# A change to a kernel

A Trainium2 kernel in raw Bass. Each change is traced through the code before it is run; then its result is given, and at the end why.

## The inputs

From the reference program:

~~~python
kernel_name = 'mk_recurrent_d2_jaxref_r8_9a9610'
~~~

The reference program's inputs, by name, type and shape:

~~~text
L0_attn_x: float32 [8, 512, 128]
L0_attn_W_dq: float32 [64, 128]
L0_attn_W_uq: float32 [128, 64]
L0_attn_W_dkv: float32 [64, 128]
L0_attn_W_uk: float32 [128, 64]
L0_attn_W_uv: float32 [128, 64]
L0_attn_W_o: float32 [128, 128]
L0_ffn_w1: float32 [8, 128, 64]
L0_ffn_b1: float32 [8, 64]
L0_ffn_w2: float32 [8, 64, 128]
L0_ffn_b2: float32 [8, 128]
L0_ffn_centroids: float32 [8, 128]
L0_ffn_w_route: float32 [8, 128]
L1_attn_Wk: float32 [64, 128]
L1_attn_bk: float32 [64]
L1_attn_Wv: float32 [128, 128]
L1_attn_bv: float32 [128]
L1_attn_Wq: float32 [64, 128]
L1_attn_bq: float32 [64]
L1_attn_gamma: float32 [128]
L1_attn_beta: float32 [128]
L1_ffn_weight: float32 [128, 128]
~~~

## The kernel

This version passes the check below. Parts that the changes do not touch are left out, as marked.

~~~python
from contextlib import ExitStack
import concourse.bass as bass
from concourse import mybir
ALU = mybir.AluOpType
ACT = mybir.ActivationFunctionType
F32 = mybir.dt.float32
BF16 = mybir.dt.bfloat16
AX_X = mybir.AxisListType.X
P = 128
HEADS, HD = 16, 8
EXPERTS, HID = 8, 64
DS = 64
VK = 128 + DS
LR = 0.01
LN_EPS = 1e-5
NORM_EPS = 1e-12
# ... lines 17 to 25 stand in the diff
UNITS = 10
ONES = 1 + 0x3F80 / 2 ** 23
LEVELS = 7
SQ = 32
# ... lines 30 to 32 left out
A_LOGIT, A_GT, A_M0, A_H, A_V = 3, 4, 5, 9, 13
# ... lines 34 to 44 left out
    return 17 + 3 * (c - 1)
def c0_u(c):
    return 15 if c == 0 else 18 + 3 * (c - 1)
def c0_s(c):
# ... lines 49 to 59 stand in the diff
}
LAST_PLAN = {
    (0, 0): ["last:zero_state", "c_y2"], (0, 1): ["c_r3"], (0, 2): ["gb0", "ln2_stats", "c_u3"], (0, 3): ["c_y3"], (0, 4): ["gb1"],
    (0, 5): ["ln2_norm", "c_out"], (0, 6): ["pv0", "gb2"], (0, 8): ["gb3"], (0, 9): ["pv1", "c_xn2t", "ln3_stats"],
# ... lines 64 to 70 left out
    (5, 5): ["c_u1", "last:c_ffn"], (5, 6): ["c_y1", "last:lev_a1"], (5, 7): ["c_r2", "last:lev_d1"], (5, 8): ["c_u2", "last:lev_a2"],
    (5, 9): ["prev:c_y2", "last:lev_d2"], (6, 0): ["prev:c_r3", "last:lev_a3"], (6, 1): ["prev:c_u3", "last:lev_d3", "last:lev_a4"],
    (6, 2): ["prev:c_y3", "last:lev_d4"], (6, 3): ["prev:c_out", "last:lev_a5"], (6, 4): ["last:lev_d5"], (6, 5): ["last:lev_a6"],
    (6, 6): ["last:lev_d6"], (6, 7): ["last:c_u0"], (6, 8): ["last:c_y0"], (6, 9): ["last:c_r1"], (7, 0): ["last:c_u1", "last:c_y1"],
# ... lines 75 to 82 stand in the diff
class SecondLayer:
    TILES3, TILES2 = 10, 5
    def __init__(self, tiles3, tiles2, vk, squares, small, banks):
        (self.xn2, self.hn, self.kq, up, self.invT, squares4, blocks,
# ... lines 87 to 97 left out
class Seq:
    def __init__(self, c):
        self.c, self.parity = c, c % 2
    def count(self, per, k):
        return self.c * per + k
# ... lines 103 to 108 stand in the diff
        return n - 3
    return n
def after(eng, sem, value):
    if value > 0:
        eng.wait_ge(sem, value)
def two_layers(nc, x_in, W_dq, W_uq, W_dkv, W_uk, W_uv, W_o, w1_in, b1_in, w2_in, b2_in, cent_in, route_in,
               Wk_in, bk_in, Wv_in, bv_in, Wq_in, bq_in, gamma_in, beta_in, sign_in, out):
    SEQS, TOK, D = x_in.shape
# ... lines 117 to 119 left out
    NC = EXPERTS * HID // P
    assert D == P and NT == 4 and SEQS == SEQUENCES and NC == 4
    with ExitStack() as ctx:
        def sb(name, shape, dt=F32):
            return ctx.enter_context(nc.sbuf_tensor(name, shape, dt))
# ... lines 125 to 128 left out
        ps_s = psum("ps_s", [P, 2, 512])
        ps_e = psum("ps_e", [P, 2, 512])
        ps_v = psum("ps_v", [P, 512])
        ps_a = psum("ps_a", [P, 512])
# ... lines 133 to 139 stand in the diff
        low_sq = sb("low_sq", [P, SQ])
        up_sq = sb("up_sq", [P, IN_SQUARE, SQ])
        strict = sb("strict", [P, P])
# ... lines 143 to 148 stand in the diff
        uqT = sb("uqT", [QL, P])
        oT = sb("oT", [P, P])
        wqeT = sb("wqeT", [P, P])
        keffT = sb("keffT", [KVL, P])
        veff = sb("veff", [KVL, P])
        w_q = sb("w_q", [P, P])
        w_k = sb("w_k", [P, P])
# ... lines 156 to 158 left out
        cent_ss = sb("cent_ss", [EXPERTS, 1])
        cent_sq = sb("cent_sq", [EXPERTS, P])
        cent_rn = sb("cent_rn", [EXPERTS, 2])
# ... lines 162 to 179 left out
        qst = [sb(f"qst{p}", [P, HEADS, TOK], BF16) for p in range(2)]
        kst = [sb(f"kst{p}", [P, HEADS, TOK], BF16) for p in range(2)]
# ... lines 182 to 190 left out
        rn = sb("rn", [P, NT])
        parts = [sb(n, [P, PARTS, TOK], BF16) for n in ("qparts", "kparts")]
# ... lines 193 to 225 left out
        small = [[None] + [sb(f"last_{n}{m}", [P, NT] + shape) for m in (1, 2)]
                 for n, shape in (("stats", [6]), ("mv", [2]), ("vare", []), ("rstd", []))]
        last = SecondLayer([t.rearrange("p a (x d) -> p (a x) d", d=P) for t in done[:SecondLayer.TILES3]],
                           [t.rearrange("p a c -> p (a c)") for t in done[SecondLayer.TILES3:SecondLayer.TILES3 + SecondLayer.TILES2]],
# ... lines 230 to 239 stand in the diff
        ss_ready ssm_ready rn_ready hi_ready mid_ready parts_ready
        cos_ready top_ready keep_ready dlt_ready ex_ready gm_ready gsum_ready grec_ready gate_ready
        ghi_ready grest_ready gmid_ready gparts_ready gelu_ready tg_ready
        nm_ready mhi_ready mrest_ready mmid_ready mparts_ready
        rden_ready attg_ready x1_ready
        diag_ready dtmp_ready inv1_ready invt_ready pair_ready blocks_ready tf_ready syg_ready out_ready""".split()
        S = {n: sem(n) for n in names}
        second_names = """c0_filled c0_emptied c1_filled c1_emptied stats1 stats2 mv1 mv2 var1 var2 rstd1 rstd2 norm1 norm2
        diag_ready dtmp_ready inv1_ready invt_ready pair_ready blocks_ready tf_ready syg_ready out_ready stored""".split()
        body.S = S
        last.S = {n: sem("last_" + n) for n in second_names}
# ... lines 251 to 253 left out
        def half(t, lv, a):
            return t[:, :, :].rearrange("p i (n a w) -> p i n a w", a=2, w=1 << lv)[:, :, :, a, :]
        def half_bank(bank, lv, a):
            return bank[:, :].rearrange("p (i n a w) -> p i n a w", i=NT, a=2, w=1 << lv)[:, :, :, a, :]
        def bcast(ap, axis, n):
            ap = ap.unsqueeze(axis)
# ... lines 260 to 266 stand in the diff
                        if step < GROUPS:
                            unit(cur, nxt, step, u)
                        for name in plan.get((step, u), []):
                            of = second if name in PLAN_SECOND else nxt if name in PLAN_NEXT else \
                                cur if name in PLAN_CURRENT or name.startswith("last:") else \
                                older if name in PLAN_OLDER else prev
                            name = name.removeprefix("last:").removeprefix("prev:")
                            if of is not None and name in pieces:
                                if name in ("pv0", "pv1"):
                                    pieces[name](of, step)
                                elif name in ("pv2", "yt"):
                                    pieces[name](of, step - 1)
# ... lines 279 to 288 stand in the diff
                iteration(*(seqs[t - behind] if t >= behind else None for behind in range(5)))
            iteration(None, *seqs[:SEQS - 5:-1])
            iteration(None, None, *seqs[:SEQS - 4:-1], plan=LAST_PLAN)
        x_view = x_in.rearrange("b (i p) d -> b p i d", p=P)
# ... lines 293 to 309 left out
        def _(sp):
            sp.dma_start(xn[:, :, :], x_view[0]).then_inc(S["x_loaded"], 16)
            for dst, src in first_loads:
                sp.dma_start(dst, src).then_inc(S["first_loaded"], 16)
            for dst, src in loads:
                sp.dma_start(dst, src).then_inc(S["loaded"], 16)
# ... lines 316 to 321 stand in the diff
                after(sp, S["x1_ready"], b.count(1, 0))
                sp.dma_start(x_res[:, :, :], dram(x_view, b)).then_inc(S["res_loaded"], 16)
# ... lines 324 to 373 stand in the diff
            sp.wait_ge(last.S["stored"], 16)
        @block.gpsimd
        def _(pool):
            g = nc.gpsimd
            steps = [0]
            def chain(ins):
                steps[0] += 1
                ins.then_inc(S["mask_step"], 1)
                pool.wait_ge(S["mask_step"], steps[0])
            chain(g.memset(b2f[:, :], 0.0))
            chain(g.memset(vecs[:, :], 0.0))
            chain(g.memset(vkrow[:, :], 0.0))
            g.memset(halfpow[:, :], -0.5).then_inc(S["small_zeroed"], 1)
            chain(g.memset(ident[:, :], 0.0))
            chain(g.affine_select(out=ident[:, :], in_=ident[:, :], compare_op=ALU.not_equal, fill=1.0, base=0,
# ... lines 389 to 410 stand in the diff
            chain(g.memset(cand[:, :, :, :], -3e38))
# ... lines 412 to 417 stand in the diff
                    chain(g.memset(vaug[:, :, odd:HEADS:FILLS, FW * odd + HD:FW * odd + HD + 1], 1.0))
                chain(g.memset(pick[:, :, :], 0.0))
                for r in range(PARTS):
                    chain(g.affine_select(out=pick[:, :, :].rearrange("p c (a f) -> p c a f", a=2),
                                          in_=pick[:, :, :].rearrange("p c (a f) -> p c a f", a=2),
                                          compare_op=ALU.not_equal, fill=1.0, base=-EXPERTS * r,
                                          pattern=[[-2, NC], [-1, 2], [0, HID]], channel_multiplier=1))
                chain(g.memset(strict[:, :], 1.0))
                chain(g.affine_select(out=strict[:, :], in_=strict[:, :], compare_op=ALU.is_gt, fill=0.0, base=0,
                                      pattern=[[1, P]], channel_multiplier=-1))
# ... lines 428 to 431 left out
                chain(g.affine_select(out=low, in_=low, compare_op=ALU.is_equal, fill=0.0, base=-1,
                                      pattern=[[-2, P // 2]], channel_multiplier=1))
# ... lines 434 to 438 left out
                for lv in range(1, IN_SQUARE + 1):
# ... lines 440 to 443 left out
                    chain(g.affine_select(out=second, in_=second, compare_op=ALU.is_ge, fill=0.0, base=0,
                                          pattern=[[-2 * w, nb], [0, w]], channel_multiplier=1))
                    chain(g.affine_select(out=second, in_=second, compare_op=ALU.is_ge, fill=0.0, base=w - 1,
                                          pattern=[[2 * w, nb], [0, w]], channel_multiplier=-1))
# ... lines 448 to 452 left out
                pool.sem_inc(S["masks_ready"], 1)
            def ln_rstd(n, b):
                r, o = second_layer(b) if n else (body, b)
                pool.wait_ge(r.S[f"mv{n}"], o.count(NT, NT))
# ... lines 457 to 462 stand in the diff
                pool.wait_ge(S["mid_ready"], b.count(2, n + 1))
                g.tensor_tensor(parts[n][:, 2, :], rest[n], parts[n][:, 1, :], ALU.subtract).then_inc(S["parts_ready"], 1)
            def token_norms(b):
                pool.wait_ge(S["ss_ready"], b.count(NT, NT))
                g.tensor_scalar(ssm[:, :], ss[:, :], NORM_EPS * NORM_EPS, None, ALU.max).then_inc(S["ssm_ready"], 1)
                pool.wait_ge(S["ssm_ready"], b.count(1, 1))
                after(pool, S["cos_ready"], b.count(1, 0))
                g.tensor_tensor(rn[:, :], ssm[:, :], halfpow[:, :], ALU.pow).then_inc(S["rn_ready"], 1)
            def gates(b):
# ... lines 472 to 474 left out
                g.tensor_copy(rows(0), bcast(gate[:, :, :], 2, PARTS)).then_inc(S["ghi_ready"], 1)
                pool.wait_ge(S["ghi_ready"], b.count(1, 1))
                g.tensor_tensor(grest[:, :, :], gate[:, :, :], gparts[:, :, 0, 0:EXPERTS], ALU.subtract).then_inc(S["grest_ready"], 1)
                pool.wait_ge(S["grest_ready"], b.count(1, 1))
                g.tensor_copy(rows(1), bcast(grest[:, :, :], 2, PARTS)).then_inc(S["gmid_ready"], 1)
                pool.wait_ge(S["gmid_ready"], b.count(1, 1))
                g.tensor_tensor(rows(2), bcast(grest[:, :, :], 2, PARTS), rows(1), ALU.subtract).then_inc(S["gparts_ready"], 1)
            def m_parts(b, half):
                H = HALF_HEADS
                pool.wait_ge(S["nm_ready"], b.count(2, half + 1))
                if half or b.c > 0:
                    pool.wait_ge(S["a_filled"], b.count(A_FILLS, a_number(b, (A_M1 - A_FILLS, A_M0)[half]) + 1))
                g.tensor_copy(mparts[:, :, 0, 0:H], nm[:, :, :]).then_inc(S["mhi_ready"], 1)
                pool.wait_ge(S["mhi_ready"], b.count(2, half + 1))
                g.tensor_tensor(nmrest[:, :, :], nm[:, :, :], mparts[:, :, 0, 0:H], ALU.subtract).then_inc(S["mrest_ready"], 1)
                pool.wait_ge(S["mrest_ready"], b.count(2, half + 1))
                g.tensor_copy(mparts[:, :, 1, 0:H], nmrest[:, :, :]).then_inc(S["mmid_ready"], 1)
                pool.wait_ge(S["mmid_ready"], b.count(2, half + 1))
                g.tensor_tensor(mparts[:, :, 2, 0:H], nmrest[:, :, :], mparts[:, :, 1, 0:H], ALU.subtract).then_inc(S["mparts_ready"], 1)
            def x1_piece(b):
# ... lines 495 to 498 left out
                pool.wait_ge(S["res_loaded"], b.count(16, 16))
                after(pool, S["out_ready"], b.count(1, -1))
                g.tensor_tensor(x1[p][:, :, :], x_res[:, :, :], att[:, :, :], ALU.add).then_inc(S["x1_ready"], 1)
            def c_gram(b):
                r, o = second_layer(b)
                pool.wait_ge(r.S["diag_ready"], o.count(P // SQ, P // SQ))
                g.tensor_tensor(r.a_sq, r.diag, bcast(low_sq[:, :], 1, NT), ALU.mult).then_inc(r.S["dtmp_ready"], 1)
                pool.wait_ge(r.S["dtmp_ready"], o.count(1, 1))
                g.tensor_tensor(r.inv_sq, bcast(eye_sq[:, :], 1, NT), r.a_sq, ALU.subtract).then_inc(r.S["inv1_ready"], 1)
                g.tensor_tensor(r.pair_up[:, 0, :, :], r.diag, bcast(up_sq[:, 0, :], 1, NT), ALU.mult).then_inc(r.S["pair_ready"], 1)
# ... lines 509 to 511 left out
            def c_out(b):
# ... lines 513 to 517 left out
                after(pool, r.S["stored"], o.count(16, 0))
                g.tensor_tensor(r.out_sb[:, :, :], x1[b.parity][:, :, :], r.syg[:, :, :], ALU.add).then_inc(r.S["out_ready"], 1)
            def zero_state(b):
                pool.wait_ge(S["e_filled"], b.count(GROUPS * UNITS, 0))
# ... lines 522 to 531 stand in the diff
            pe.wait_ge(S["const_ready"], 1)
            pe.wait_ge(S["first_loaded"], FIRST_LOADED)
            done = [0]
            def prep(ins):
                done[0] += 1
                ins.then_inc(S["prep_pe"], 1)
            def ready(n):
                pe.wait_ge(S["prep_out"], n)
# ... lines 540 to 548 left out
            ready(7)
            prep(mm(ps_a[:, 0:P], nat["dkv"][:, :], keffT[:, :], start=True, stop=True))
            ready(8)
# ... lines 552 to 558 stand in the diff
                prep(tr(ps_s[:, 0, 0:P], nat["wv"][:, :], ident[:, :]))
                prep(tr(ps_s[:, 1, 0:P], nat["sg"][:, :], ident[:, :]))
                prep(mm(ps_e[:, 0, 0:VK], ones_row[:, :], vkrow[:, :], start=True, stop=True))
                ready(17)
                prep(tr(ps_e[:, 1, 0:2 * EXPERTS], rw[:, :], ident[0:2 * EXPERTS, 0:2 * EXPERTS]))
# ... lines 564 to 570 stand in the diff
                r, o = second_layer(b)
                after(pe, r.S["c0_emptied"], o.count(C0_FILLS, n))
            def c1_fill(b, n):
                r, o = second_layer(b)
                after(pe, r.S["c1_emptied"], o.count(C1_FILLS, n))
            def tok(i):
                return slice(i * P, (i + 1) * P)
            def xnt(b):
# ... lines 579 to 583 left out
            def qk(b, n):
                a_fill(b, A_Q + n)
                mm(ps_a[:, :], (w_q, w_k)[n][:, :], xnT[b.parity][:, :], start=True, stop=True).then_inc(S["a_filled"], 1)
# ... lines 587 to 591 left out
            def logits(b):
# ... lines 593 to 596 left out
            def gt(b):
# ... lines 598 to 607 left out
            def gb(b, c):
                a_fill(b, A_GB + c)
                mm(ps_a[:, :], pick[:, c, :], gT[:, :], start=True, stop=True).then_inc(S["a_filled"], 1)
            def out_piece(b):
                a_fill(b, A_OUT)
                pe.wait_ge(S["b2_ready"], PARTS)
                for i in range(NT):
                    for c in range(NC):
                        mm(ps_a[:, tok(i)], hid[:, c, tok(i)], w2s[:, c, :], start=(i == 0 and c == 0), stop=False,
                           skip_group_check=True)
                    last = mm(ps_a[:, tok(i)], gT[:, tok(i)], b2s[:, :], start=False, stop=True, skip_group_check=True)
                last.then_inc(S["a_filled"], 1)
            def m_rows(b, half):
                a_fill(b, (A_M0, A_M1)[half])
                pe.wait_ge(S["mparts_ready"], b.count(2, half + 1))
# ... lines 623 to 626 left out
            def unit(cur, nxt, grp, u):
# ... lines 628 to 631 left out
            def e_unit(b, grp, u):
                q, k = qst[b.parity], kst[b.parity]
                bank = u % 2
                after(pe, S["e_emptied"], b.count(GROUPS * UNITS, UNITS * grp + u - 1))
                if grp % 2 == 0 and u == 0:
                    pe.wait_ge(S["mrow_loaded"], b.count(32, 8 * grp + 16))
# ... lines 638 to 641 left out
                else:
                    step = 384 if u < 8 else 256
                    diag = ps_e[:, bank, :].rearrange("p (a c) -> p a c", c=P)[:, 0:step // P + 1:step // P, :]
# ... lines 645 to 651 stand in the diff
                q, k = qst[b.parity], kst[b.parity]
# ... lines 653 to 670 stand in the diff
                    after(pe, S["v_emptied"], b.count(2 * FILLS, 2 * (grp // FILLS)))
                    if grp == 0:
                        pe.wait_ge(S["v_ready"], b.count(1, 1))
                        pe.wait_ge(S["a_emptied"], b.count(A_FILLS, a_number(b, A_V) + 1))
                pe.wait_ge(S["e_emptied"], b.count(GROUPS * UNITS, UNITS * grp + (4, 8, 10)[piece]))
# ... lines 676 to 682 left out
            def yt(b, grp):
                if grp % FILLS < FILLS - 1:
                    return
                pe.wait_ge(S["v_emptied"], b.count(2 * FILLS, 2 * (grp // FILLS) + 1))
# ... lines 687 to 703 left out
            def c_kt(b):
# ... lines 705 to 707 left out
                mm(r.ps_c0[:, :], wkT[:, :], r.hT[:, :], start=True, stop=True).then_inc(r.S["c0_filled"], 1)
            def c_qt(b):
                r, o = second_layer(b)
                c1_fill(b, C1_QT)
                mm(r.ps_c1[:, :], wqT[:, :], r.hT[:, :], start=True, stop=True).then_inc(r.S["c1_filled"], 1)
# ... lines 713 to 740 left out
            def lev_a(b, lv):
# ... lines 742 to 751 left out
                else:
                    pe.wait_ge(r.S["blocks_ready"], blocks_moved(b))
                    for i in range(NT):
                        last = mm(r.ps_c0[H:P, H * i:H * i + H], r.gram[0:H, i, H:P], r.inv_lo[0:H, i, :], start=True, stop=True,
                                  skip_group_check=True)
# ... lines 757 to 760 left out
            def lev_d(b, lv):
# ... lines 762 to 774 left out
                else:
                    for i in range(NT):
                        last = mm(r.ps_c1[0:H, H * i:H * i + H], r.a_hi[H:P, i, :], r.invT[H:P, i, H:P], start=True, stop=True,
                                  skip_group_check=True)
# ... lines 779 to 785 left out
            def c_r(b, c):
                r, o = second_layer(b)
                c0_fill(b, c0_r(c))
                mm(r.ps_c0[:, 0:P], r.kT[:, tok(c)], r.state[:, :], start=True, stop=True).then_inc(r.S["c0_filled"], 1)
# ... lines 790 to 797 left out
            def c_y(b, c):
# ... lines 799 to 807 left out
                else:
                    mm(r.ps_c0[:, 0:P], r.vk[:, c, VK - P:VK], r.u_sb[:, :], start=True, stop=True).then_inc(r.S["c0_filled"], 1)
            pieces = {"xnt": xnt, "q": lambda b: qk(b, 0), "k": lambda b: qk(b, 1), "v": v, "logits": logits, "gt": gt,
# ... lines 811 to 824 left out
        def _(act):
            af = nc.scalar.activation
            copy = nc.scalar.copy
            sqrt_hd = float(HD) ** 0.5
            act.wait_ge(S["first_loaded"], FIRST_LOADED)
            af(cent_sq[:, :], nat["cent"][:, :], ACT.Square, accum_out=cent_ss[:, :]).then_inc(S["cent_ss_ready"], 1)
# ... lines 831 to 850 stand in the diff
                prep(9, wvk[:, P:P + DS], ps_c0[:, 0:DS])
                prep(10, wqT[:, DS:P], ps_c1[:, 0:DS])
                prep(11, vecT[:, :], ps_v[:, 0:NC + 4])
                act.wait_ge(S["prep_out"], 12)
                nc.scalar.mul(bq_lr[:, :], vecT[:, NC + 3:NC + 4], LR).then_inc(S["prep_out"], 1)
                prep(12, wvk[:, 0:P], ps_s[:, 0, 0:P])
                act.wait_ge(S["prep_pe"], 13)
                af(sgT[:, :], ps_s[:, 1, 0:P], ACT.Sign).then_inc(S["prep_sign"], 1)
                act.wait_ge(S["prep_sign"], 1)
                nc.scalar.mul(sgT[:, :], sgT[:, :], 0.5).then_inc(S["prep_out"], 1)
                prep(14, vkbias[:, :], ps_e[:, 0, 0:VK])
                act.wait_ge(S["cent_rn_ready"], 1)
                nc.scalar.mul(rw[0:EXPERTS, :], nat["cent"][:, :], cent_rn[:, 1:2]).then_inc(S["prep_out"], 1)
# ... lines 864 to 872 left out
            def xnt(b):
                a_full(b, A_XNT)
                copy(xnT[b.parity][:, :], ps_a[:, :]).then_inc(S["a_emptied"], 1)
                after(act, S["rn_ready"], b.count(1, 0))
                for i in range(NT):
# ... lines 878 to 884 stand in the diff
                after(act, S["pv_used"], b.count(3 * GROUPS, 0))
                by_turn = ps_a[:, :].rearrange("p (i h t d) -> p i h t d", i=NT, t=FILLS, d=HD)
                copy(vaug[:, :, 0:HEADS:FILLS, 0:HD], by_turn[:, :, :, 0, :]).then_inc(S["v_ready"], 1)
                copy(vaug[:, :, 1:HEADS:FILLS, FW:FW + HD], by_turn[:, :, :, 1, :]).then_inc(S["a_emptied"], 1)
            def gates(b):
                act.wait_ge(S["dlt_ready"], b.count(1, 1))
                af(ex[:, :, :], dlt[:, :, :], ACT.Exp).then_inc(S["ex_ready"], 1)
            def gt(b):
                a_full(b, A_GT)
                copy(gT[:, :], ps_a[:, :].bitcast(BF16)[0:MAXROW, 0:TOK]).then_inc(S["a_emptied"], 1)
            def h(b, c):
                a_full(b, A_H + c)
                after(act, S["gelu_ready"], b.count(1, 0))
                af(hid[:, c, :], ps_a[:, :], ACT.Identity, bias=vecT[:, c:c + 1]).then_inc(S["a_emptied"], 1)
            def gelu(b):
                act.wait_ge(S["a_emptied"], b.count(A_FILLS, a_number(b, A_H + NC)))
                af(hid[:, :, :], hid[:, :, :], ACT.Gelu).then_inc(S["gelu_ready"], 1)
            def out_piece(b):
                a_full(b, A_OUT)
                af(tG[:, :], ps_a[:, :], ACT.Tanh).then_inc(S["tg_ready"], 1)
            def m_rows(b, half):
                a_full(b, (A_M0, A_M1)[half])
                after(act, S["mscratch_written"], b.count(32, 16 * half))
                copy(mrow[:, :], ps_a[:, :].bitcast(BF16)[0:PARTS * 32, 0:TOK]).then_inc(S["a_emptied"], 1)
            def unit(cur, nxt, grp, u):
                if cur is None:
                    return
                act.wait_ge(S["e_filled"], cur.count(GROUPS * UNITS, UNITS * grp + u + 1))
                if u in (0, 4, 8):
                    after(act, S["pv_used"], cur.count(3 * GROUPS, 3 * (grp - 1) + u // 4 + 1))
                af(prob[:, u, :], ps_e[:, u % 2, :], ACT.Exp).then_inc(S["e_emptied"], 1)
            def pv(b, grp):
                if grp != FILLS - 1:
                    return
                act.wait_ge(S["pv_used"], b.count(3 * GROUPS, 3 * grp + 3))
# ... lines 920 to 924 left out
            def c_ht(b):
                r, o = second_layer(b)
                c1_full(b, C1_HT)
                af(r.hT[:, :], r.ps_c1[:, :], ACT.Identity, bias=vecT[:, NC + 1:NC + 2], scale=vecT[:, NC:NC + 1]).then_inc(r.S["c1_emptied"], 1)
# ... lines 929 to 932 left out
            def c_qt(b):
                r, o = second_layer(b)
                c1_full(b, C1_QT)
                af(r.qT[:, :], r.ps_c1[:, :], ACT.Identity, bias=bq_lr[:, :], scale=LR).then_inc(r.S["c1_emptied"], 1)
# ... lines 937 to 957 left out
            def c_ffn(b):
# ... lines 959 to 961 left out
                af(r.tF[:, :], r.ps_c1[:, :], ACT.Tanh).then_inc(r.S["tf_ready"], 1)
# ... lines 963 to 966 left out
            pieces = {"xnt": xnt, "q": lambda b: split_hi(b, 0), "k": lambda b: split_hi(b, 1), "v": v, "gates": gates, "gt": gt,
# ... lines 968 to 972 left out
            for lv in range(1, LEVELS):
                pieces[f"lev_a{lv}"] = lambda b, lv=lv: lev_a(b, lv)
            pieces[f"lev_d{IN_SQUARE}"] = lev_d
            run(act, pieces, unit, prepare)
# ... lines 977 to 994 stand in the diff
                dve.wait_ge(S["prep_out2"], 2)
                vec.tensor_copy(b2p[:, 0, :], b2r[:, 0, :]).then_inc(S["prep_out2"], 1)
                dve.wait_ge(S["prep_out2"], 3)
                vec.tensor_tensor(b2r[:, 1, :], b2r[:, 0, :], b2p[:, 0, :], ALU.subtract).then_inc(S["prep_out2"], 1)
                dve.wait_ge(S["prep_out2"], 4)
                vec.tensor_copy(b2p[:, 1, :], b2r[:, 1, :]).then_inc(S["prep_out2"], 1)
                dve.wait_ge(S["prep_out2"], 5)
                vec.tensor_tensor(b2p[:, 2, :], b2r[:, 1, :], b2p[:, 1, :], ALU.subtract).then_inc(S["prep_out2"], 1)
                dve.wait_ge(S["prep_out2"], 6)
                for r in range(PARTS):
                    vec.tensor_copy(b2s[QUAD * r:QUAD * (r + 1), :], b2p[QUAD * r:QUAD * (r + 1), r, :]).then_inc(S["b2_ready"], 1)
                dve.wait_ge(S["const_ready"], 4)
                dve.wait_ge(S["prep_out"], PREP_OUT)
            def settle():
                dve.wait_ge(S["masks_ready"], 1)
# ... lines 1010 to 1017 left out
            def ln_stats(n, b):
                r, o = second_layer(b) if n else (body, b)
                if n == 0:
                    dve.wait_ge(S["x_loaded"], o.count(16, 16))
# ... lines 1022 to 1044 left out
            def split_rest(b, n):
                dve.wait_ge(S["hi_ready"], b.count(2, n + 1))
                after(dve, S["parts_ready"], b.count(2, 0))
                vec.tensor_tensor(rest[n], ps_a[:, :], parts[n][:, 0, :], ALU.subtract).then_inc(S["a_emptied"], 1)
            def logits(b):
# ... lines 1050 to 1058 left out
            def gates(b):
# ... lines 1060 to 1082 left out
            def unit(cur, nxt, mgrp, u):
                if nxt is None:
                    return
                i, keys, hds = S_UNIT[u]
# ... lines 1087 to 1089 left out
                h0 = head_of(mgrp, hds[0])
# ... lines 1091 to 1102 left out
            def yt(b, grp):
                fill = grp // FILLS
# ... lines 1105 to 1135 left out
            def lev_d(b, lv):
                r, o = second_layer(b)
                H = P // 2
                def bank(t, rows, width):
                    return t[rows, 0:NT * width].rearrange("p (i c) -> p i c", c=width)
                if lv <= IN_SQUARE:
                    c0_full(b, c0_d(lv))
                    vec.tensor_tensor(r.inv_sq, r.inv_sq, bank(r.ps_c0, slice(0, P), SQ), ALU.subtract).then_inc(r.S["c0_emptied"], 1)
# ... lines 1144 to 1149 left out
                elif lv == IN_SQUARE + 1:
                    c0_full(b, c0_d(lv))
                    rows = slice(SQ, 2 * SQ)
                    vec.tensor_scalar(r.inv_lo[rows, :, 0:SQ], bank(r.ps_c0, rows, SQ), -1.0, None, ALU.mult).then_inc(r.S["c0_emptied"], 1)
                    c1_full(b, c1_dt(lv))
                    rows = slice(0, SQ)
                    vec.tensor_scalar(r.invT[rows, :, SQ:2 * SQ], bank(r.ps_c1, rows, SQ), -1.0, None, ALU.mult).then_inc(r.S["invt_ready"], 1)
                    rows = slice(H, H + SQ)
                    vec.tensor_scalar(r.invT[rows, :, H + SQ:P], bank(r.ps_c1, rows, SQ), -1.0, None, ALU.mult).then_inc(r.S["c1_emptied"], 1)
                else:
                    c1_full(b, c1_dt(lv))
                    vec.tensor_scalar(r.invT[0:H, :, H:P], bank(r.ps_c1, slice(0, H), H), -1.0, None, ALU.mult).then_inc(r.S["c1_emptied"], 1)
# ... lines 1162 to 1172 left out
            def c_y(b, c):
# ... lines 1174 to 1180 left out
                else:
                    c1_full(b, C1_Y)
                    after(dve, r.S["syg_ready"], o.count(1, 0))
                    vec.tensor_tensor(r.sy[:, :, :], r.ps_c1[:, :].rearrange("p (i d) -> p i d", i=NT), r.xn2[:, :, :], ALU.add)\
# ... lines 1185 to 1191 stand in the diff
                pieces[f"c_r{c}"] = lambda b, c=c: c_r(b, c)
                pieces[f"c_y{c}"] = lambda b, c=c: c_y(b, c)
            for lv in range(1, LEVELS):
                pieces[f"lev_d{lv}"] = lambda b, lv=lv: lev_d(b, lv)
# ... lines 1196 to 1198 left out
S_UNIT = [(i, (P * i, P * i + P), (0, 1, 2, 3)) for i in range(4)] + [
# ... lines 1200 to 1223 left out
~~~

## The check

Each version is built for the chip and then run in the instruction-level simulator with its race detector on. The run must end, and the outputs must be finite and agree with the reference within bounds. A version can fail by a data race, a semaphore race, a deadlock, NaN or inf, wrong values, a read of memory that it has not written, or a refusal by the build. The simulator fills memory that was never written with NaN and refuses most reads of bytes that still belong to an earlier tile.

## Change 1, to the kernel above

~~~diff
--- before.py
+++ after.py
@@ -17,9 +17,10 @@
 NEG = -1e30
 PARTS = 3
 QUAD = 32
+STACK_DMAS, WRITE_DMAS = 4, 6
 PAIRS = PARTS * PARTS * HD
-FINE = 32
 MAXROW = 96
+SROWS = PAIRS + PARTS
 HALF_HEADS = 8
 GROUPS, GH = 4, 4
 FILLS, FH, FW = 2, 8, 16
@@ -49,11 +50,12 @@
     return 16 if c == 0 else 19 + 3 * (c - 1)
 PLAN = {
     (0, 0): ["c_y2"], (0, 1): ["c_r3", "gb0"], (0, 2): ["ln2_stats", "c_u3"], (0, 3): ["c_y3"], (0, 4): ["gb1", "ln2_norm"],
+    (0, 5): ["rn"],
     (0, 6): ["pv0", "c_xn2t", "ln3_stats", "c_out", "gb2"], (0, 7): ["ln3_norm"], (0, 8): ["gb3"], (0, 9): ["pv1", "c_ht"],
     (1, 0): ["load_x", "c_kt", "c_qt", "m_rows1"], (1, 1): ["c_vk", "out"], (1, 2): ["c_gram", "pv2"], (1, 3): ["logits"],
     (1, 4): ["yt", "c_ffn", "gates"], (1, 5): ["lev_a1"], (1, 6): ["pv0"], (1, 7): ["lev_d1"], (1, 8): ["gt"],
-    (1, 9): ["pv1", "lev_a2"], (2, 0): ["ln1_stats", "lev_d2", "m_parts0"], (2, 2): ["ln1_norm", "lev_a3", "pv2"], (2, 3): ["lev_d3"],
-    (2, 4): ["yt", "m_rows0", "zero"], (2, 5): ["lev_a4", "xnt"], (2, 6): ["pv0", "q", "lev_d4"], (2, 8): ["lev_a5", "k"],
+    (1, 9): ["pv1", "lev_a2"], (2, 0): ["ln1_stats", "lev_d2", "m_parts0"], (2, 2): ["ln1_rstd", "ln1_norm", "lev_a3", "pv2"], (2, 3): ["lev_d3"],
+    (2, 4): ["yt", "m_rows0"], (2, 5): ["lev_a4", "xnt"], (2, 6): ["pv0", "q", "lev_d4"], (2, 8): ["lev_a5", "k"],
     (2, 9): ["pv1", "lev_d5"], (3, 0): ["stacks0", "h0"], (3, 1): ["lev_a6"], (3, 2): ["h1", "lev_d6", "pv2"], (3, 3): ["c_u0"],
     (3, 4): ["h2", "yt", "c_y0"], (3, 5): ["c_r1"], (3, 6): ["pv0", "c_u1"], (3, 7): ["c_y1", "h3"], (3, 8): ["c_r2"],
     (3, 9): ["pv1", "c_u2"], (4, 0): ["m_parts1", "gelu", "stacks1"], (4, 1): ["pv2"], (4, 2): ["v"], (4, 3): ["yt", "x1"],
@@ -75,8 +77,9 @@
     (7, 1): ["last:c_r2"], (7, 2): ["last:c_u2"], (7, 3): ["last:c_y2"], (7, 4): ["last:c_r3"], (7, 5): ["last:c_u3"],
     (7, 6): ["last:c_y3"], (7, 7): ["last:c_out"],
 }
-PLAN_SECOND = ("load_x", "ln1_stats", "ln1_norm", "xnt", "q", "k", "stacks0", "stacks1", "zero")
-PLAN_NEXT = ("logits", "gates", "gt", "h0", "h1", "h2", "h3", "gelu", "v", "m_parts0", "m_rows0", "m_parts1")
+HEAD = ("load_x", "ln1_stats", "ln1_rstd", "ln1_norm", "xnt", "q", "k")
+PLAN_SECOND = ("load_x", "ln1_stats", "ln1_rstd", "ln1_norm", "xnt", "q", "k", "stacks0", "stacks1")
+PLAN_NEXT = ("rn", "logits", "gates", "gt", "h0", "h1", "h2", "h3", "gelu", "v", "m_parts0", "m_rows0", "m_parts1")
 PLAN_OLDER = ("c_y2", "c_r3", "c_u3", "c_y3", "c_out")
 PLAN_CURRENT = ("gb0", "gb1", "gb2", "gb3", "out", "pv0", "pv1", "pv2", "yt", "x1", "m_rows1", "zero_state")
 SEQUENCES = 8
@@ -103,6 +106,10 @@
 def head_of(grp, hh):
     return FH * (grp // FILLS) + FILLS * hh + grp % FILLS
 def a_number(b, n):
+    if b.c == 1 and n < 0:
+        return n - 3
+    if b.c == 0 and A_LOGIT <= n < A_H:
+        return n + 3
     if b.c == 0 and n < 0:
         return n - A_XNT
     if b.c == SEQUENCES - 1 and n >= A_H:
@@ -133,7 +140,6 @@
         ps_c0 = psum("ps_c0", [P, 512])
         ps_c1 = psum("ps_c1", [P, 512])
         ident = sb("ident", [P, P])
-        coarse = sb("coarse", [TOK // FINE - 1, 2, TOK], BF16)
         identb = sb("identb", [P, P], BF16)
         negmask = sb("negmask", [P, P], BF16)
         eye_sq = sb("eye_sq", [P, SQ])
@@ -143,6 +149,7 @@
         pick = sb("pick", [MAXROW, NC, P], BF16)
         halfpow = sb("halfpow", [P, 4])
         ones_row = sb("ones_row", [1, P])
+        ones_bf = sb("ones_bf", [PARTS, TOK], BF16)
         nat = {n: sb("nat_" + n, s) for n, s in (
             ("dq", [QL, P]), ("uq", [P, QL]), ("dkv", [KVL, P]), ("uk", [P, KVL]), ("uv", [P, KVL]), ("o", [P, P]),
             ("wk", [DS, P]), ("wv", [P, P]), ("wq", [DS, P]), ("sg", [P, P]), ("cent", [EXPERTS, P]))}
@@ -230,10 +237,11 @@
                            parts[0][:, :, :].rearrange("p r q -> p (r q)").bitcast(F32).rearrange("p (i d) -> p i d", i=NT),
                            [rest[1][:, P * n:P * n + P] for n in range(3)], small, (ps_s[:, 0, :], ps_s[:, 1, :]))
         max_scratch = nc.dram_tensor("max_scratch", (PARTS * 32, TOK), BF16).ap()
-        scratch = nc.dram_tensor("split_scratch", (2, PARTS, P, TOK), BF16).ap()
-        names = """const_ready mask_step loaded prep_pe prep_out prep_out2 prep_sign small_zeroed b2_ready stack_zeroed0 stack_zeroed1
-        first_loaded cent_ss_ready cent_rn_ready masks_ready coarse_ready coarse_loaded
-        x_loaded res_loaded scratch_written stack_loaded0 stack_loaded1 mscratch_written mrow_loaded stored
+        q_scratch = nc.dram_tensor("q_scratch", (2, HD, PARTS, HEADS, TOK), BF16).ap()
+        k_scratch = nc.dram_tensor("k_scratch", (2, PARTS, HD, HEADS, TOK), BF16).ap()
+        names = """const_ready mask_step loaded ones_ready ones_loaded prep_pe prep_out prep_out2 prep_sign small_zeroed b2_ready
+        first_loaded cent_ss_ready cent_rn_ready masks_ready
+        x_loaded res_loaded scratch_written stack_loaded0_0 stack_loaded1_0 stack_loaded0_1 stack_loaded1_1 mscratch_written mrow_loaded stored
         a_filled a_emptied c0_filled c0_emptied c1_filled c1_emptied pv_used yt_filled v_emptied v_ready
         s_filled s_emptied e_filled e_emptied
         stats0 stats1 stats2 mv0 mv1 mv2 var0 var1 var2 rstd0 rstd1 rstd2 norm0 norm1 norm2
@@ -260,7 +268,7 @@
             shape = list(ap.shape)
             shape[axis] = n
             return ap.to_broadcast(shape)
-        def run(eng, pieces, unit, prepare=None, settle=None):
+        def run(eng, pieces, unit, prepare=None, settle=None, before_scores=None):
             def iteration(second, nxt, cur, prev, older, plan=PLAN):
                 for step in range(1 + max(at[0] for at in plan)):
                     for u in range(UNITS):
@@ -279,10 +287,19 @@
                                 else:
                                     pieces[name](of)
             seqs = [Seq(c) for c in range(SEQS)]
-            iteration(seqs[0], None, None, None, None)
+            def head(b, names):
+                for name in names:
+                    if name in pieces:
+                        pieces[name](b)
+            head(seqs[0], HEAD + ("rn_first",))
             if prepare is not None:
                 prepare()
-            iteration(seqs[1], seqs[0], None, None, None)
+            head(seqs[1], HEAD[:1])
+            head(seqs[0], ("stacks0", "stacks1"))
+            head(seqs[1], HEAD[1:] + ("stacks0", "stacks1"))
+            if before_scores is not None:
+                before_scores()
+            iteration(None, seqs[0], None, None, None)
             if settle is not None:
                 settle()
             for t in range(2, SEQS):
@@ -316,6 +333,9 @@
             sp.wait_ge(S["small_zeroed"], 1)
             for dst, src in zero_loads:
                 sp.dma_start(dst, src).then_inc(S["loaded"], 16)
+            sp.wait_ge(S["ones_ready"], 1)
+            for p in range(2):
+                sp.dma_start(kst[p][PAIRS:SROWS, :, :], bcast(ones_bf[:, :], 1, HEADS)).then_inc(S["ones_loaded"], 16)
             def dram(view, b):
                 return view[b.c]
             def load_residual(b):
@@ -324,50 +344,40 @@
             def load_x(b):
                 if b.c == 0:
                     return
-                after(sp, S["parts_ready"], b.count(2, 0))
+                sp.wait_ge(S["parts_ready"], b.count(2, -1))
                 sp.dma_start(xn[:, :, :], dram(x_view, b)).then_inc(S["x_loaded"], 16)
-            def coarse_rows(b):
-                if b.c < 2:
-                    n = TOK // FINE - 1
-                    sp.wait_ge(S["coarse_ready"], 2)
-                    sp.wait_ge(S[f"stack_zeroed{b.c}"], 2)
-                    for m, stack in enumerate((qst, kst)):
-                        sp.dma_start(stack[b.c][PAIRS:PAIRS + n, :, :], coarse[:, m:m + 1, :].to_broadcast([n, HEADS, TOK]))\
-                            .then_inc(S["coarse_loaded"], 16)
             def write_parts(b, n):
-                after(sp, S["stack_loaded1"], b.count(192, 0))
-                sp.wait_ge(S["parts_ready"], b.count(2, n + 1))
-                sp.dma_start(scratch[n].rearrange("r s q -> s r q"), parts[n][:, :, :]).then_inc(S["scratch_written"], 16)
+                after(sp, S[f"stack_loaded1_{b.parity}"], 16 * STACK_DMAS * (b.c // 2))
+                for r, ready in enumerate(("hi_ready", "mid_ready", "parts_ready")):
+                    sp.wait_ge(S[ready], b.count(2, n + 1))
+                    to = (q_scratch[b.parity][:, r], k_scratch[b.parity][r])[n]
+                    sp.dma_start(to.rearrange("d h q -> h d q"), parts[n][:, r, :]).then_inc(S["scratch_written"], 16)
             def load_stacks(b, half):
                 heads = slice(HALF_HEADS * half, HALF_HEADS * (half + 1))
                 span = slice(HALF_HEADS * TOK * half, HALF_HEADS * TOK * (half + 1))
-                loaded = S[f"stack_loaded{half}"]
-                sp.wait_ge(S[f"stack_zeroed{b.parity}"], 3)
+                loaded = S[f"stack_loaded{half}_{b.parity}"]
                 after(sp, S["e_filled"], b.count(GROUPS * UNITS, GROUPS * UNITS * (half - 3) // 2))
-                sp.wait_ge(S["scratch_written"], b.count(32, 32))
-                q_rows = scratch[0].rearrange("r (d h) q -> (r d) (h q)", d=HD)[:, span]
-                k_rows = scratch[1].rearrange("r (d h) q -> (r d) (h q)", d=HD)[:, span]
+                sp.wait_ge(S["scratch_written"], 16 * b.count(WRITE_DMAS, WRITE_DMAS))
+                q_rows = q_scratch[b.parity].rearrange("d r h q -> (d r) (h q)")[:, span]
+                k_rows = k_scratch[b.parity].rearrange("s d h q -> (s d) (h q)")[:, span]
                 n3 = PARTS * HD
                 for s in range(PARTS):
                     sp.dma_start(qst[b.parity][n3 * s:n3 * s + n3, heads, :].rearrange("p h q -> p (h q)"), q_rows,
                                  max_dma_last_dim=4096).then_inc(loaded, 16)
-                    for r in range(PARTS):
-                        lo = n3 * s + HD * r
-                        sp.dma_start(kst[b.parity][lo:lo + HD, heads, :].rearrange("p h q -> p (h q)"), k_rows[HD * s:HD * s + HD, :],
-                                     max_dma_last_dim=4096).then_inc(loaded, 16)
+                sp.dma_start(kst[b.parity][0:PAIRS, heads, :].rearrange("p h q -> p (h q)"), bcast(k_rows, 1, PARTS)).then_inc(loaded, 16)
             def m_rows(b, half):
                 sp.wait_ge(S["a_emptied"], b.count(A_FILLS, a_number(b, (A_M0, A_M1)[half]) + 1))
                 after(sp, S["mrow_loaded"], b.count(32, 16 * half))
                 sp.dma_start(max_scratch, mrow[:, :]).then_inc(S["mscratch_written"], 16)
                 sp.wait_ge(S["mscratch_written"], b.count(32, 16 * half + 16))
-                sp.dma_start(qst[b.parity][MAXROW:MAXROW + PARTS, HALF_HEADS * half:HALF_HEADS * (half + 1), :].rearrange("r h q -> r (h q)"),
+                sp.dma_start(qst[b.parity][PAIRS:SROWS, HALF_HEADS * half:HALF_HEADS * (half + 1), :].rearrange("r h q -> r (h q)"),
                              max_scratch.rearrange("(r h) q -> r h q", r=PARTS)[:, 0:HALF_HEADS, :].rearrange("r h q -> r (h q)"),
                              max_dma_last_dim=4096).then_inc(S["mrow_loaded"], 16)
             def c_out(b):
                 r, o = second_layer(b)
                 sp.wait_ge(r.S["out_ready"], o.count(1, 1))
                 sp.dma_start(dram(out_view, b), r.out_sb[:, :, :]).then_inc(r.S["stored"], 16)
-            run(sp, {"zero": coarse_rows, "gb0": load_residual, "load_x": load_x, "q": lambda b: write_parts(b, 0), "k": lambda b: write_parts(b, 1),
+            run(sp, {"gb0": load_residual, "load_x": load_x, "q": lambda b: write_parts(b, 0), "k": lambda b: write_parts(b, 1),
                      "stacks0": lambda b: load_stacks(b, 0), "stacks1": lambda b: load_stacks(b, 1),
                      "m_rows0": lambda b: m_rows(b, 0), "m_rows1": lambda b: m_rows(b, 1), "c_out": c_out}, lambda *a: None)
             sp.wait_ge(body.S["stored"], 16 * (SEQS - 1))
@@ -389,22 +399,11 @@
                                   pattern=[[-1, P]], channel_multiplier=1))
             chain(g.tensor_copy(identb[:, :], ident[:, :]))
             chain(g.memset(ones_row[:, :], 1.0))
+            g.memset(ones_bf[:, :], 1.0).then_inc(S["ones_ready"], 1)
             g.memset(body.state, 0.0).then_inc(S["const_ready"], 1)
             chain(g.memset(negmask[:, :], 0.0))
             chain(g.affine_select(out=negmask[:, :], in_=negmask[:, :], compare_op=ALU.is_ge, fill=NEG, base=0,
                                   pattern=[[-1, P]], channel_multiplier=1))
-            chain(g.memset(coarse[:, 0, :], NEG))
-            chain(g.memset(coarse[:, 1, :], 1.0))
-            g.affine_select(out=coarse[:, 0, :], in_=coarse[:, 0, :], compare_op=ALU.is_gt, fill=0.0, base=FINE,
-                            pattern=[[-1, TOK]], channel_multiplier=FINE).then_inc(S["coarse_ready"], 1)
-            pool.wait_ge(S["coarse_ready"], 1)
-            blocks = coarse[:, 1, :].rearrange("p (n w) -> p n w", w=FINE)
-            g.affine_select(out=blocks, in_=blocks, compare_op=ALU.is_equal, fill=0.0, base=-1,
-                            pattern=[[1, TOK // FINE], [0, FINE]], channel_multiplier=-1).then_inc(S["coarse_ready"], 1)
-            pool.wait_ge(S["coarse_ready"], 2)
-            pool.wait_ge(S["cent_ss_ready"], 1)
-            chain(g.tensor_scalar(cent_rn[:, 0:1], cent_ss[:, :], NORM_EPS * NORM_EPS, None, ALU.max))
-            g.tensor_tensor(cent_rn[:, 1:2], cent_rn[:, 0:1], halfpow[0:EXPERTS, 0:1], ALU.pow).then_inc(S["cent_rn_ready"], 1)
             for n, t in enumerate((wkT[:, 0:DS], wqT[:, 0:DS])):
                 g.memset(t, 0.0).then_inc(S["const_ready"], 1)
                 pool.wait_ge(S["const_ready"], n + 2)
@@ -412,6 +411,10 @@
             chain(g.memset(mparts[:, :, :, :], 0.0))
             chain(g.memset(gparts[:, :, :, :], 0.0))
             g.memset(gT[:, :], 0.0).then_inc(S["const_ready"], 1)
+            def centroids():
+                pool.wait_ge(S["cent_ss_ready"], 1)
+                chain(g.tensor_scalar(cent_rn[:, 0:1], cent_ss[:, :], NORM_EPS * NORM_EPS, None, ALU.max))
+                g.tensor_tensor(cent_rn[:, 1:2], cent_rn[:, 0:1], halfpow[0:EXPERTS, 0:1], ALU.pow).then_inc(S["cent_rn_ready"], 1)
             def masks():
                 chain(g.memset(vaug[:, :, :, :], 0.0))
                 for odd in range(FILLS):
@@ -457,6 +460,8 @@
                 g.tensor_scalar(r.vare[n][:, :], r.mv[n][:, :, 1], LN_EPS, None, ALU.add).then_inc(r.S[f"var{n}"], 1)
                 pool.wait_ge(r.S[f"var{n}"], o.count(1, 1))
                 g.tensor_tensor(r.rstd[n][:, :], r.vare[n][:, :], halfpow[:, :], ALU.pow).then_inc(r.S[f"rstd{n}"], 1)
+                if n == 0 and b.c == 0:
+                    centroids()
             def split_rest(n, b):
                 pool.wait_ge(S["a_emptied"], b.count(A_FILLS, a_number(b, A_Q + n) + 1))
                 g.tensor_copy(parts[n][:, 1, :], rest[n]).then_inc(S["mid_ready"], 1)
@@ -522,10 +527,10 @@
                 g.memset(last.state, 0.0)
                 g.memset(last.invT, 0.0)
                 g.memset(last.inv_lo, 0.0).then_inc(last.S["blocks_ready"], 1)
-            run(pool, {"ln1_norm": lambda b: ln_rstd(0, b), "ln2_norm": lambda b: ln_rstd(1, b), "ln3_norm": lambda b: ln_rstd(2, b),
-                       "q": lambda b: split_rest(0, b), "k": lambda b: split_rest(1, b), "xnt": token_norms, "gates": gates,
+            run(pool, {"ln1_rstd": lambda b: ln_rstd(0, b), "ln2_norm": lambda b: ln_rstd(1, b), "ln3_norm": lambda b: ln_rstd(2, b),
+                       "q": lambda b: split_rest(0, b), "k": lambda b: split_rest(1, b), "rn_first": token_norms, "rn": lambda b: token_norms(b) if b.c > 0 else None, "gates": gates,
                        "m_parts0": lambda b: m_parts(b, 0), "m_parts1": lambda b: m_parts(b, 1), "x1": x1_piece, "c_gram": c_gram, "c_out": c_out,
-                       "zero_state": zero_state}, lambda *a: None, masks)
+                       "zero_state": zero_state}, lambda *a: None, before_scores=masks)
         @block.tensor
         def _(pe):
             mm, tr = nc.tensor.matmul, nc.tensor.transpose
@@ -552,7 +557,7 @@
             def prepare():
                 pe.wait_ge(S["const_ready"], 4)
                 pe.wait_ge(S["loaded"], LOADED)
-                pe.wait_ge(S["coarse_loaded"], 32)
+                pe.wait_ge(S["ones_loaded"], 32)
                 prep(tr(ps_c0[:, 0:DS], nat["wk"][:, :], ident[0:DS, 0:DS]))
                 prep(tr(ps_c1[:, 0:DS], nat["wq"][:, :], ident[0:DS, 0:DS]))
                 prep(tr(ps_v[:, 0:NC + 4], vecs[:, :], ident[0:NC + 4, 0:NC + 4]))
@@ -564,7 +569,6 @@
                 ready(PREP_OUT)
             def settle():
                 pe.wait_ge(S["masks_ready"], 1)
-                pe.wait_ge(S["coarse_loaded"], 64)
             def a_fill(b, n):
                 after(pe, S["a_emptied"], b.count(A_FILLS, a_number(b, n)))
             def c0_fill(b, n):
@@ -645,7 +649,7 @@
                 mm(diag, negmask[:, :], bcast(identb[:, :], 1, len(todo)), start=True, stop=False, skip_group_check=True)
                 for hh, j, at in todo:
                     hd = head_of(grp, hh)
-                    last = mm(ps_e[:, bank, at:at + TOK - P * j], k[:, hd, tok(j)], q[:, hd, P * j:TOK],
+                    last = mm(ps_e[:, bank, at:at + TOK - P * j], k[0:SROWS, hd, tok(j)], q[0:SROWS, hd, P * j:TOK],
                               start=False, stop=True, skip_group_check=True)
                 last.then_inc(S["e_filled"], 1)
             def s_unit(b, grp, u):
@@ -653,18 +657,16 @@
                 bank = u % 2
                 after(pe, S["s_emptied"], b.count(GROUPS * UNITS, UNITS * grp + u - 1))
                 if grp % 2 == 0 and u == 0:
-                    pe.wait_ge(S[f"stack_loaded{grp // 2}"], b.count(192, 192))
+                    pe.wait_ge(S[f"stack_loaded{grp // 2}_{b.parity}"], 16 * STACK_DMAS * (b.c // 2 + 1))
                 i, keys, hds = S_UNIT[u]
                 for n, hh in enumerate(hds):
                     w = keys[1] - keys[0]
                     hd = head_of(grp, hh)
-                    last = mm(ps_s[:, bank, w * n:w * (n + 1)], q[0:MAXROW, hd, tok(i)], k[0:MAXROW, hd, keys[0]:keys[1]],
+                    last = mm(ps_s[:, bank, w * n:w * (n + 1)], q[0:PAIRS, hd, tok(i)], k[0:PAIRS, hd, keys[0]:keys[1]],
                               start=(n == 0), stop=True, skip_group_check=True)
                 if u < NT:
-                    for lo in range(0, P, FINE):
-                        last = mm(ps_s[lo:lo + FINE, bank, :].rearrange("p (a c) -> p a c", a=GH)[:, :, lo:lo + FINE],
-                                  identb[0:FINE, 0:FINE], bcast(negmask[0:FINE, 0:FINE], 1, GH), start=False, stop=True,
-                                  skip_group_check=True)
+                    last = mm(ps_s[:, bank, :].rearrange("p (a c) -> p a c", a=GH), identb[:, :], bcast(negmask[:, :], 1, GH),
+                              start=False, stop=True, skip_group_check=True)
                 last.then_inc(S["s_filled"], 1)
             def pv(b, grp, piece):
                 if piece == 0:
@@ -831,20 +833,15 @@
             def prep(n, dst, src, scale=None):
                 act.wait_ge(S["prep_pe"], n)
                 (copy(dst, src) if scale is None else nc.scalar.mul(dst, src, scale)).then_inc(S["prep_out"], 1)
-            perm = lambda w: w.rearrange("c (h d) -> c d h", d=HD)
-            perm_out = lambda w: w.rearrange("c (d h) -> c d h", d=HD)
             prep(1, uqT[:, :], ps_a[0:QL, 0:P])
             prep(2, oT[:, :], ps_c0[:, 0:P])
             prep(3, wqeT[:, :], ps_c1[:, 0:P])
-            prep(4, perm_out(w_q[:, :]), perm(ps_a[:, 0:P]), 1.0 / sqrt_hd)
+            prep(4, w_q[:, :], ps_a[:, 0:P], 1.0 / sqrt_hd)
             prep(5, veff[:, :], ps_c0[0:KVL, 0:P])
             prep(6, keffT[:, :], ps_c1[0:KVL, 0:P])
             prep(7, w_v[:, :], ps_c0[:, 0:P])
-            prep(8, perm_out(w_k[:, :]), perm(ps_a[:, 0:P]))
+            prep(8, w_k[:, :], ps_a[:, 0:P])
             def prepare():
-                for stack in (qst, kst):
-                    af(stack[1][64:P, :, :].bitcast(F32), ident[64:P, 0:1].unsqueeze(2).to_broadcast([64, HEADS, TOK // 2]),
-                       ACT.Copy, scale=0.0).then_inc(S["stack_zeroed1"], 1)
                 act.wait_ge(S["loaded"], LOADED)
                 act.wait_ge(S["const_ready"], 4)
                 prep(9, wkT[:, DS:P], ps_c0[:, 0:DS])
@@ -878,7 +875,7 @@
                     af(tG[:, i * P:(i + 1) * P], xn[:, i, :], ACT.Square, accum_out=ss[:, i:i + 1]).then_inc(S["ss_ready"], 1)
             def split_hi(b, n):
                 a_full(b, A_Q + n)
-                after(act, S["scratch_written"], b.count(32, 0))
+                after(act, S["scratch_written"], 16 * b.count(WRITE_DMAS, 0))
                 copy(parts[n][:, 0, :], ps_a[:, :]).then_inc(S["hi_ready"], 1)
             def v(b):
                 a_full(b, A_V)
@@ -977,18 +974,7 @@
         @block.vector
         def _(dve):
             vec = nc.vector
-            def zero_rows(stack, p):
-                vec.memset(stack[p][64:P, :, :].bitcast(F32), 0.0).then_inc(S[f"stack_zeroed{p}"], 1)
-            def ones_rows(p):
-                dve.wait_ge(S[f"stack_zeroed{p}"], 2)
-                vec.memset(kst[p][MAXROW:MAXROW + PARTS, :, :].bitcast(F32), ONES).then_inc(S[f"stack_zeroed{p}"], 1)
-            zero_rows(qst, 0)
-            def zero_piece(b):
-                if b.c == 0:
-                    zero_rows(kst, 0)
             def prepare():
-                ones_rows(0)
-                ones_rows(1)
                 dve.wait_ge(S["loaded"], LOADED)
                 vec.tensor_scalar(w2s[:, :, :], w2s[:, :, :], 0.5, None, ALU.mult).then_inc(S["prep_out2"], 1)
                 vec.tensor_scalar(b2r[:, 0, :], b2f[:, :], 0.5, None, ALU.mult).then_inc(S["prep_out2"], 1)
@@ -1185,7 +1171,7 @@
                         .then_inc(r.S["c1_emptied"], 1)
             pieces = {"ln1_stats": lambda b: ln_stats(0, b), "ln2_stats": lambda b: ln_stats(1, b), "ln3_stats": lambda b: ln_stats(2, b),
                       "ln1_norm": lambda b: ln_norm(0, b), "ln2_norm": lambda b: ln_norm(1, b), "ln3_norm": lambda b: ln_norm(2, b),
-                      "q": lambda b: split_rest(b, 0), "k": lambda b: split_rest(b, 1), "logits": logits, "gates": gates, "zero": zero_piece,
+                      "q": lambda b: split_rest(b, 0), "k": lambda b: split_rest(b, 1), "logits": logits, "gates": gates,
                       "out": out_piece, "m_parts0": lambda b: m_parts(b, 0), "m_parts1": lambda b: m_parts(b, 1), "pv2": pv, "yt": yt, "c_vk": c_vk, "c_gram": c_gram, "c_ffn": c_ffn}
             for c in range(NC):
                 pieces[f"gb{c}"] = lambda b, c=c: gb(b, c)
~~~

### Trace

1. Hunks in order.
- Constants: `STACK_DMAS, WRITE_DMAS = 4, 6`, `SROWS = 75`; `FINE` goes.
- Plans: adds `rn` and `ln1_rstd`, drops `zero`, adds `HEAD`.
- `a_number`: two new cases.
- Buffers and names: `coarse` out, `ones_bf` in; `q_scratch` and `k_scratch` by parity; `stack_loaded` by half and parity.
- `run`: the heads of sequences 0 and 1 come first, and `before_scores` is new.
- SP: ones DMAs, `load_x`, `write_parts`, `load_stacks`, `m_rows`.
- Pool: `ones_bf`, `centroids`, `rn`.
- PE: waits, operands 0:75 and 0:72, one mask matmul.
- ACT: unpermuted `w_q`/`w_k`, no stack zeroing, a new scratch wait. DVE: no zeroing.

2. Does `a_number` match the new fill order of `ps_a`? In the old steady order, one iteration fills gb0-3, m_rows1, out, logits, gt, m_rows0, xnt, q, k, h0-3, v, which is 17 fills. With `A_LOGIT`=3 and `A_H`=9, xnt of the next sequence is 6, so `A_XNT` = 6-17 = -11. Now head 0 fills 0,1,2 (`n - A_XNT`). Head 1 gives 17-11-3 = 3, then 4, 5. Logits, gt and m0 of sequence 0 become 6, 7, 8; h0 is 9 and v 13. In iteration t=2, gb(0) starts at 14, m1 is 18, out 19, logits(1) 20 and xnt(2) 34-11 = 23. No gap and no duplicate. In `m_parts`, half 0 with c=1 uses n=1, which neither new case touches: it waits for 19, and M1(0) is fill 18. Half 1 with c=0 waits for 9, and M0(0) is 8. Uses in left-out lines are not visible.

3. Can the new start deadlock? SP finishes `write_parts(0)`, then `load_x(1)` waits `parts_ready` >= 1, met by q of sequence 0. Pool does `ln1_rstd(0)`, then `centroids()`, which waits `cent_ss_ready`, the first ACT instruction. ACT `prepare` waits `cent_rn_ready`, set before Pool's q split. PE `prepare` waits `ones_loaded` 32; both DMAs are issued before SP's `run`, after a Pool memset that waits on no other engine. ACT xnt(1) waits `rn_ready` 1, which Pool reaches through `rn_first` before head 1. ACT's split for sequence 1 waits `scratch_written` 96: six DMAs of sequence 0, all issued by then. No cycle is found.

4. Is `rn` run once per sequence? The first iteration has nxt=0, where the lambda returns nothing. At t=2, nxt=1 runs at (0,5) and waits `ss_ready` 8 and `cos_ready` 1, the latter from logits(0) in the iteration before. ACT xnt(2) at (2,5) waits `rn_ready` 2. The drain iteration has nxt=7, so the last one is covered too. Logits stay at (1,3), behind (0,5).

5. `load_x` waits `b.count(2, -1)`, one fewer than before. Does `xn` still have readers? Its readers are stats and norm, the PE transposes, the ACT Squares and Pool's `split_rest` of q, whose `rest[0]` is `xn`. ACT issues the Squares before `split_hi(b,0)`; the Trainium skill's PSUM page calls the ScalarE queue strict FIFO, and q's `hi_ready` feeds the DVE rest, Pool mid and `parts_ready` chain. The first increment therefore follows all `xn` reads; k reads `xnT`.

6. Stack rows: q partition is 24s + 3d + r, holding part r of dimension d. For k, `bcast(k_rows, 1, PARTS)` yields (s d), r, the same 24s + 3d + r, holding part s. The 72 products cover all (s, r, d). With unpermuted weights the parts partition is 8h + d, and `"d h q -> h d q"` writes that order. The element counts are 72·4096 = 24·3·4096 and 128·512 = 16·8·512, though the ranks differ between the two sides. SBUF keeps partitions in dim 0. Whether the builder accepts unequal ranks is not shown; this stays a residual risk.

7. Semaphore totals. `load_stacks` issues 3 q DMAs and 1 k DMA, so 64 per half. PE waits 64·(c//2+1) on its own parity: 64 for c=0,1, 128 for c=2, 256 for c=7. Could c=2's increments stand in for c=0's? Loading c=2 half 0 waits `e_filled` 80-60 = 20, far after PE's wait for c=0; half 1 waits 40. `write_parts` gives 96 per sequence, and waits are at multiples of 96. Sequence c+1's writes need its `hi_ready`, which ACT issues only after 96(c+1), so partial completions cannot fill a count.

8. The parity scratch: `write_parts(2)` waits only `stack_loaded1_0` 64. Are the half 0 reads still in flight? Its `hi_ready` 5 needs PE's q(2), queued after PE's s_unit(0, grp 0), which waited `stack_loaded0_0` 64. That orders them. Within one sequence each slice has its own wait: hi from ACT, mid and low from Pool.

9. Unwritten bytes: scores read rows 0:72, all loaded by the stacks. Exponent matmuls read 0:75, where q rows 72:75 come from `m_rows` (`mrow_loaded` wait) and k rows 72:75 from the ones DMAs (`ones_loaded` 32 covers both parities). Rows 75 and up were zeroed before and are no longer read by these matmuls. Zeroing and coarse waits vanish together with their writers.

10. Mask: `negmask` is 0 for p >= j, else -1e30. `identb`ᵀ·`negmask` repeated four times fills 512 columns of the bank, hiding key > query on the diagonal tiles of units 0-3. It follows four matmuls of which only n=0 has start, so every bit is set and it adds. The exponent side already used the whole triangle as `lhsT`, and the q slice starts at `P*j`, so the coarse rows are not needed.

11. Pool `masks` memsets `vaug`; does ACT v(0) race it? `masks` precedes Pool's gates(0), whose `gparts_ready` leads to gt on PE, then h0-3 and v(0). Ordered. Semaphores: four names leave and four come, no growth. SBUF loses 2 KiB per partition and gains 1 KiB.

12. Weighing: counts, parities and row layouts all close. The riskiest new access is the half 0 read of `q_scratch[0]` against the write for sequence 2, closed by `pe.wait_ge(S[f"stack_loaded{grp // 2}_{b.parity}"], ...)` ahead of q(2). What remains is the builder's view of DMA operands of unequal rank and hidden uses of `a_number` or `FINE`. A pass is expected.

Verdict before the run: it passes the check (chance of passing: 80 in 100).

### Result

The version passed the check. It also gave the right result on a Trainium2 chip.

## Why change 1 passed

A near version failed with a semaphore race:

~~~text
SemaphoreRace: SP (I-124) increments semaphore 118:stack_loaded0 from 64 to 80 and is not ordered after PE (I-1130)'s wait for it >= 64, which can be met by SP (I-102) (incremented it to 16), SP (I-103) (incremented it to 32), SP (I-104) (incremented it to 48), SP (I-105) (incremented it to 64) and also by SP (I-103) (incremented it to 32), SP (I-104) (incremented it to 48), SP (I-105) (incremented it to 64) and this update: on hardware the wait may pass after either.
~~~

From that version to this one:

~~~diff
--- before.py
+++ after.py
@@ -242,5 +242,5 @@
         names = """const_ready mask_step loaded ones_ready ones_loaded prep_pe prep_out prep_out2 prep_sign small_zeroed b2_ready
         first_loaded cent_ss_ready cent_rn_ready masks_ready
-        x_loaded res_loaded scratch_written stack_loaded0 stack_loaded1 mscratch_written mrow_loaded stored
+        x_loaded res_loaded scratch_written stack_loaded0_0 stack_loaded1_0 stack_loaded0_1 stack_loaded1_1 mscratch_written mrow_loaded stored
         a_filled a_emptied c0_filled c0_emptied c1_filled c1_emptied pv_used yt_filled v_emptied v_ready
         s_filled s_emptied e_filled e_emptied
@@ -348,5 +348,5 @@
                 sp.dma_start(xn[:, :, :], dram(x_view, b)).then_inc(S["x_loaded"], 16)
             def write_parts(b, n):
-                after(sp, S["stack_loaded1"], 16 * b.count(STACK_DMAS, -STACK_DMAS))
+                after(sp, S[f"stack_loaded1_{b.parity}"], 16 * STACK_DMAS * (b.c // 2))
                 for r, ready in enumerate(("hi_ready", "mid_ready", "parts_ready")):
                     sp.wait_ge(S[ready], b.count(2, n + 1))
@@ -356,5 +356,5 @@
                 heads = slice(HALF_HEADS * half, HALF_HEADS * (half + 1))
                 span = slice(HALF_HEADS * TOK * half, HALF_HEADS * TOK * (half + 1))
-                loaded = S[f"stack_loaded{half}"]
+                loaded = S[f"stack_loaded{half}_{b.parity}"]
                 after(sp, S["e_filled"], b.count(GROUPS * UNITS, GROUPS * UNITS * (half - 3) // 2))
                 sp.wait_ge(S["scratch_written"], 16 * b.count(WRITE_DMAS, WRITE_DMAS))
@@ -658,5 +658,5 @@
                 after(pe, S["s_emptied"], b.count(GROUPS * UNITS, UNITS * grp + u - 1))
                 if grp % 2 == 0 and u == 0:
-                    pe.wait_ge(S[f"stack_loaded{grp // 2}"], 16 * b.count(STACK_DMAS, STACK_DMAS))
+                    pe.wait_ge(S[f"stack_loaded{grp // 2}_{b.parity}"], 16 * STACK_DMAS * (b.c // 2 + 1))
                 i, keys, hds = S_UNIT[u]
                 for n, hh in enumerate(hds):
~~~

The head now runs `load_stacks` for sequences 0 and 1 before any score. The easiest break is a wait for one sequence's stack met by the other's DMAs.

The near version shows it. Both sequences increment `stack_loaded0`, four DMAs of 16 each, and PE waits for 64. The message says SP I-102 to I-105 can meet PE I-1130's wait, and so can I-103, I-104, I-105 and I-124. I-124 is likely the first half 0 stack DMA of sequence 1. By the message, PE's wait for 64 then does not show which of these two sets met it. The message states the rule. The skill's DMA page agrees: two DMAs in flight on one semaphore can fill each other's count, and completion is not FIFO per issuing engine.

In this version `loaded = S[f"stack_loaded{half}_{b.parity}"]` separates sequences 0 and 1, and PE waits for `16 * STACK_DMAS * (b.c // 2 + 1)`, 64 for both. The next user of parity 0 is sequence 2. Its loads stand behind `after(sp, S["e_filled"], ...)`, at 20 for half 0 and 40 for half 1. PE fills those e units an iteration after its stack waits for sequence 0, so each increment follows the wait. Before the change, `load_stacks` for sequence 1 waited on `scratch_written` 64 and shared one scratch, whose rewrite waited for `stack_loaded1` 192, so sequence 1's loads were issued only after sequence 0's half 1 loads had landed.

The trace in hindsight. The forecast was right. Step 7 decided it: 64 per half, PE's wait on its own parity, and `e_filled` 20 and 40 ahead of sequence 2's loads; these recount correctly. Step 11 is false in "four names leave and four come": six leave (`stack_zeroed0`, `stack_zeroed1`, `coarse_ready`, `coarse_loaded`, `stack_loaded0`, `stack_loaded1`) and six come (`ones_ready`, `ones_loaded` and four `stack_loaded` names). No growth still holds. The doubt of step 6 about DMA sides of unequal rank is settled: the build took them and the values were right. The fill numbers of step 2 rested partly on constants left out, and the pass bears them out.

To carry over. When loads for two sequences are hoisted ahead of the first consumer's wait, check each DMA semaphore for increments of the later sequence that nothing orders after the earlier wait or after the increments that it counts. Give each buffer in flight its own semaphore and recount the wait per buffer.
